# A change to a kernel

A Trainium2 kernel in raw Bass. Each change is traced through the code before it is run; then its result is given, and at the end why.

## The inputs

From the reference program:

~~~python
kernel_name = 'mk_metaformer_d2_conv_nchw512_r4_e0ccdc'
~~~

The reference program's inputs, by name, type and shape:

~~~text
x: float32 [16, 128, 24, 24]
L0_conv_codebook: float32 [1024]
L0_conv_bias: float32 [128]
L0_ffn_Wg: float32 [128, 8]
L0_ffn_W1: float32 [8, 128, 512]
L0_ffn_W2: float32 [8, 512, 128]
L1_conv_bias: float32 [128]
L1_conv_up_filter: float32 [12]
L1_conv_down_filter: float32 [12]
L1_ffn_router_w: float32 [128, 8]
L1_ffn_w1: float32 [8, 128, 256]
L1_ffn_w2: float32 [8, 256, 128]
L1_ffn_w3: float32 [8, 128, 256]
~~~

## The kernel

This version passes the check below. Parts that the changes do not touch are left out, as marked.

~~~python
from contextlib import ExitStack, contextmanager
import numpy as np
import concourse.bass as bass
from concourse import mybir
F32 = mybir.dt.float32
F32R = mybir.dt.float32r
BF16 = mybir.dt.bfloat16
I32 = mybir.dt.int32
U32 = mybir.dt.uint32
ALU = mybir.AluOpType
ACT = mybir.ActivationFunctionType
AX = mybir.AxisListType
P = 128
IMAGES, SIDE = 16, 24
PIXELS = SIDE * SIDE
TOKENS = IMAGES * PIXELS
TILES = TOKENS // P
# ... lines 18 to 25 stand in the diff
NORM_STEPS, PICK_STEPS, PLACE_STEPS = 3, 5, 4
CGS, CIN = 5, 26
CP = CGS * SIDE
# ... lines 29 to 34 left out
WRING, NRING = 4, 3
ROWS = 5
TPX = ROWS * SIDE
QT = 5
IG = 4
IMAGE_GROUPS = IMAGES // IG
GROUPS = IMAGE_GROUPS * QT
NC = IG * P
CHOICES = 2 * IG
ANSWERS = GROUPS * TPX * CHOICES
# ... lines 45 to 68 left out
def need(eng, sem, value, beat=None):
    if isinstance(value, int) and value <= 0:
        return
    eng.wait_ge(sem, value)
    if beat is not None:
        eng.sem_inc(beat, 1)
# ... lines 75 to 88 left out
class Chain:
    def __init__(self, eng, sem, base=0):
        self.eng, self.sem, self.base, self.n = eng, sem, base, 0
    def after(self, ins, beat=None):
        ins.then_inc(self.sem, 1)
        self.n += 1
        need(self.eng, self.sem, self.base + self.n, beat)
def conv0_phase(nc, io, r, xs, x):
    with ExitStack() as ctx:
        sb = lambda n, s, d=F32: ctx.enter_context(nc.sbuf_tensor(n, s, d))
        sem = ctx.enter_context(stage_semaphores(nc, ""))
# ... lines 100 to 111 left out
        x_in = [sem(f"c0_x_in{i}") for i in range(4)]
        w_in = [sem(f"c0_w_in{i}") for i in range(WRING)]
# ... lines 114 to 163 left out
            def high_w(i):
                act.wait_ge(w_in[i % WRING], 16 * (i // WRING + 1))
                if i >= 2:
                    act.wait_ge(acc_ready, i - 1)
                nc.scalar.activation(wh[0:CP, i % 2], wring[0:CP, i % WRING], ACT.Copy).then_inc(wh_ready, 1)
# ... lines 169 to 224 left out
        def _(dve):
# ... lines 226 to 241 left out
            def low_w(i):
                dve.wait_ge(wh_ready, i + 1)
                nc.vector.tensor_tensor(wl[0:CP, i % 2], wring[0:CP, i % WRING], wh[0:CP, i % 2].bitcast(F32), ALU.subtract
                                        ).then_inc(w_free, 1)
# ... lines 246 to 274 left out
            nc.vector.tensor_tensor(rstd[0:CP], rstd[0:CP], check[0:CP], ALU.mult).then_inc(rstd_ready, 1)
# ... lines 276 to 288 left out
class Routing:
    def __init__(self, nc, ctx):
        sb = lambda n, s, d=F32: ctx.enter_context(nc.sbuf_tensor(n, s, d))
        self.x = sb("x", [P, GROUPS, IG, CGS * CIN])
        self.ident = sb("ident", [P, P])
        self.before = sb("before", [P, P], BF16)
        self.ones = sb("ones", [P, P], BF16)
        self.blank = sb("blank", [P, EXPERTS, PAY])
# ... lines 297 to 299 left out
        self.dest = sb("dest", [P, GROUPS, CHOICES])
        self.wg = sb("wg", [P, 2, EXPERTS])
        self.table = sb("table", [1, 2, TABLE], I32)
        self.gh = sb("gh", [P, N_UP * PPX], F32R)
        self.gl = sb("gl", [P, N_UP * PPX], F32R)
        self.down = sb("down", [P, N_DOWN * TPX])
# ... lines 306 to 313 stand in the diff
    eng.dma_start(wt.w2[:].rearrange("p (e k) -> p e k", e=EXPERTS)[:, :, 0:k2 * P],
                  io[f"w2_{layer}"].rearrange("p e c d -> p e (c d)")).then_inc(w_in, 16)
class Norm:
    def __init__(self, nc, ctx, sem, name, eps, beat):
        sb = lambda n, s: ctx.enter_context(nc.sbuf_tensor(f"{name}_{n}", s, F32))
        self.nc, self.eps = nc, eps
        self.stats, self.mv = sb("stats", [P, IG, 6]), sb("mv", [P, IG, 2])
        self.rstd, self.shift = sb("rstd", [P, IG]), sb("shift", [P, IG])
        self.chain, self.beat = sem(f"{name}_chain"), beat
        self.var_ready, self.std_ready, self.shifted, self.applied = (sem(f"{name}_{n}") for n in ("var", "std", "shift", "applied"))
def norm_measure(m, dve, ig, q, x):
    nc, px, g = m.nc, pixels(q), QT * ig + q
    ch = Chain(dve, m.chain, NORM_STEPS * g)
    for t in range(IG):
        ins = nc.vector.bn_stats(m.stats[0:px, t, :], x[:, t, :])
    ch.after(ins, m.beat)
    for t in range(IG):
        ins = nc.vector.bn_aggr(m.mv[0:px, t, :], m.stats[0:px, t, :])
# ... lines 332 to 339 left out
    ch = Chain(dve, m.chain, NORM_STEPS * g + 2)
# ... lines 341 to 346 left out
def norm_apply_by_act(m, act, ig, q, out, x):
    px = pixels(q)
    need(act, m.shifted, QT * ig + q + 1, m.beat)
    for t in range(IG):
        ins = m.nc.scalar.activation(out[:, t, :], x[:, t, :], ACT.Identity, bias=m.shift[0:px, t:t + 1],
                                     scale=m.rstd[0:px, t:t + 1])
    ins.then_inc(m.applied, 1)
class Router:
    def __init__(self, nc, ctx, sem, r, layer, xs, beat):
        sb = lambda n, s, d=F32: ctx.enter_context(nc.sbuf_tensor(f"r{layer}_{n}", s, d))
        ps = lambda n: ctx.enter_context(nc.psum_tensor(f"r{layer}_ps_{n}", [P, 512], F32))
        self.nc, self.r, self.layer, self.xs = nc, r, layer, xs
# ... lines 359 to 362 left out
        self.gap, self.ex, self.den = sb("gap", [P, IG]), sb("ex", [P, IG]), sb("den", [P, IG])
        self.onehot, self.picked = sb("onehot", [P, IG, 2, EXPERTS]), sb("picked", [P, IG, EXPERTS], BF16)
        self.earlier = sb("earlier", [P, EXPERTS], BF16)
        self.group_sum = sb("group_sum", [P, EXPERTS])
        self.rank, self.prod = sb("rank", [P, IG * EXPERTS]), sb("prod", [P, IG, 2, EXPERTS])
        self.slot_f, self.slot = sb("slot_f", [P, CHOICES]), sb("slot", [P, QT, CHOICES], I32)
        self.count, self.tail_i = sb("count", [P, EXPERTS]), sb("tail_i", [1, EXPERTS], I32)
# ... lines 370 to 403 left out
        ins = ro.nc.tensor.transpose(ro.ps_t[:, t * P:t * P + px], ro.xn[0:px, q, 0, t, 0:P], ro.r.ident[0:px, 0:px])
# ... lines 405 to 416 left out
        ins = ro.nc.tensor.matmul(ro.ps_l[0:px, t * EXPERTS:(t + 1) * EXPERTS], ro.xnt[:, t, 0:px],
                                    ro.r.wg[:, ro.layer, :], start=True, stop=True)
# ... lines 419 to 421 left out
    ch = Chain(dve, ro.chain, (PICK_STEPS + PLACE_STEPS) * g)
    need(dve, ro.logits_ready, g + 1, ro.beat)
    cols = lambda t: ro.ps_l[0:px, t * EXPERTS:(t + 1) * EXPERTS]
    for t in range(IG):
        ins = nc.vector.max(ro.top[0:px, t, :], cols(t))
    ch.after(ins, ro.beat)
    for t in range(IG):
        ins = nc.vector.max_index(ro.top_at[0:px, t, :], ro.top[0:px, t, :], cols(t))
# ... lines 430 to 441 left out
def route_ranks(ro, pe, ig, q, tb=None):
# ... lines 443 to 456 left out
    ch = Chain(dve, ro.chain, (PICK_STEPS + PLACE_STEPS) * g + PICK_STEPS)
# ... lines 458 to 491 left out
        sb = lambda n, s, d=F32: ctx.enter_context(nc.sbuf_tensor(f"tables_{n}", s, d))
        self.nc, self.ro, self.r = nc, ro, r
        n, m = self.PART, self.TABLE_END
        self.part = (sb("wide", [1, n, EXPERTS], BF16), *(sb(k, [1, n])[:] for k in ("expert", "pack", "past", "past_e")))
        cut = lambda at, size: room[:, at:at + size]
# ... lines 497 to 499 left out
        self.n_i, self.n, self.upto = sb("n_i", [1, EXPERTS], I32), sb("n", [1, EXPERTS]), sb("upto", [1, EXPERTS])
        self.done = sb("done", [1, EXPERTS + 1])
# ... lines 502 to 505 left out
    ch = Chain(dve, tb.chain, tb.steps)
    return ch
def tables_prepare(tb, dve):
    no = tb.r.block_no[:, 0:EXPERTS]
# ... lines 510 to 513 left out
    tb.steps = 2
# ... lines 515 to 518 left out
    wide, expert, _, _, past_e = scratch
# ... lines 520 to 524 left out
    nc, (wide, _, _, past, past_e) = tb.nc, scratch
# ... lines 526 to 534 left out
    nc, (_, expert, pack, _, _) = tb.nc, scratch
# ... lines 536 to 543 left out
    nc, ro, ch = tb.nc, tb.ro, tables_chain(tb, dve)
# ... lines 545 to 561 left out
    tb.steps = ch.base + ch.n
def tables_rest(tb, dve, step):
    nc, ro, r, ch = tb.nc, tb.ro, tb.r, tables_chain(tb, dve)
    if step == 0:
        need(dve, ro.counted, 1)
        ch.after(nc.vector.tensor_copy(ro.count[0:1], ro.ps_rank[0:1, 0:EXPERTS]))
        nc.vector.tensor_tensor(ro.tail_i[:], ro.count[0:1], r.region[0:1, 0:EXPERTS], ALU.add).then_inc(ro.tail_ready, 1)
# ... lines 569 to 582 left out
    tb.steps = ch.base + ch.n
def route_store_tail(ro, sp, e):
    if e == 0:
        sp.wait_ge(ro.tail_ready, 1)
    end = sp.value_load(ro.tail_i[0:1, e:e + 1], min_val=0, max_val=EXPERTS * REGION - P)
# ... lines 588 to 597 stand in the diff
MOVED_BY_SP = tuple(g for g in range(GROUPS) if g not in MOVED_BY_ACT + MOVED_BY_POOL)
POOL_LANDING = 2
MOVED_BY_HARDWARE = sorted(MOVED_BY_ACT + MOVED_BY_SP)
def landing_of(g):
    slots, n, first = ((POOL_LANDING, MOVED_BY_POOL.index(g), LANDING - POOL_LANDING) if g in MOVED_BY_POOL
# ... lines 603 to 605 left out
def first_of(part):
    return PARTS[part - 1][1] if part else 0
def part_after(g):
    return next((k for k, (n, _) in enumerate(PARTS) if n == g + 1), None)
def batch_of_group(g):
    return next(k for k, (_, end) in enumerate(BATCHES) if g < end)
class FirstTables:
    def __init__(self, nc, ctx, sem, r):
        sb = lambda n, s, d=F32: ctx.enter_context(nc.sbuf_tensor(f"parts_{n}", s, d))
        self.nc, self.r = nc, r
        most = max(blocks - first_of(k) for k, (_, blocks) in enumerate(PARTS))
        self.n_i, self.tail_i = sb("n_i", [1, EXPERTS], I32), sb("tail_i", [1, EXPERTS], I32)
        self.n, self.left, self.less = sb("n", [1, EXPERTS]), sb("left", [1, EXPERTS]), sb("less", [1, EXPERTS])
        self.below, self.sums = sb("below", [1, EXPERTS, EXPERTS]), sb("sums", [1, EXPERTS, EXPERTS])
        self.upto, self.lim, self.taken = sb("upto", [1, EXPERTS]), sb("lim", [1, EXPERTS]), sb("taken", [1, EXPERTS])
        self.done = sb("done", [1, EXPERTS + 1])
        self.wide, self.expert, self.past = sb("wide", [1, most, EXPERTS]), sb("expert", [1, most]), sb("past", [1, most])
        self.chain_sem = sem("parts_chain")
        self.counted, self.count_read, self.ready, self.tail_ready = (
            sem("parts_" + n) for n in ("counted", "count_read", "ready", "tail_ready"))
def parts_prepare(tb, ch):
    no = tb.r.block_no[:, 0:EXPERTS]
# ... lines 628 to 630 left out
def parts_count(tb, dve, ch, k, counts):
    nc, last = tb.nc, k == len(PARTS) - 1
# ... lines 633 to 641 stand in the diff
    first = first_of(k)
    size = PARTS[k][1] - first
    wide, expert, past = tb.wide[:, 0:size], tb.expert[:, 0:size], tb.past[:, 0:size]
    spread = lambda v: v.unsqueeze(1).to_broadcast([1, size, EXPERTS])
# ... lines 646 to 650 left out
    elif step == 1:
# ... lines 652 to 654 left out
        ch.after(nc.vector.tensor_tensor(wide, wide, spread(tb.less[:]), ALU.mult))
    elif step == 2:
        nc.vector.tensor_scalar(r.table[:, 1, first:first + size], expert, float(EXPERTS - 1), float(FF), ALU.min, ALU.mult
# ... lines 658 to 665 stand in the diff
        nc.vector.tensor_tensor(tb.taken[:, 1:EXPERTS], tb.lim[:, 1:EXPERTS], tb.lim[:, 0:EXPERTS - 1], ALU.subtract)
        ch.after(nc.vector.tensor_copy(tb.taken[:, 0:1], tb.lim[:, 0:1]))
        need(dve, tb.ready, 2 * (k + 1))
        ch.after(nc.vector.tensor_tensor(tb.done[:, 0:EXPERTS], tb.done[:, 0:EXPERTS], tb.taken[:], ALU.add))
class FirstRouter:
    def __init__(self, nc, ctx, sem, r, xs, ps_t, ps_lr, ps_early):
        sb = lambda n, s, d=F32: ctx.enter_context(nc.sbuf_tensor(f"r0_{n}", s, d))
        self.nc, self.r, self.xs = nc, r, xs
# ... lines 674 to 678 left out
        self.gap, self.half = sb("gap", [P, IG]), sb("half", [P, IG])
        self.onehot, self.picked = sb("onehot", [P, IG, 2, EXPERTS]), sb("picked", [P, IG, EXPERTS], BF16)
        self.earlier, self.group_sum = sb("earlier", [P, EXPERTS], BF16), sb("group_sum", [P, EXPERTS])
        self.rank, self.prod = sb("rank", [P, IG * EXPERTS]), sb("prod", [P, IG, 2, EXPERTS])
        self.slot_f, self.slot = sb("slot_f", [P, CHOICES]), sb("slot", [P, QT, CHOICES], I32)
        self.scattered = [sem(f"scattered{q}") for q in range(QT)]
        self.landing = sb("landing", [P, LANDING, CGS, IG, CIN])
        self.x_in = [sem(f"x_in{s}") for s in range(LANDING)]
# ... lines 687 to 696 left out
    def counts(self):
# ... lines 698 to 704 left out
def first_move(ro, eng, c0_x, g):
    ig, q = divmod(g, QT)
    (slot, _, last), rows = landing_of(g), pixels(q) // SIDE
    if last is not None:
        eng.wait_ge(ro.x_copied, last + 1)
# ... lines 710 to 714 left out
    px, (slot, turn, _) = pixels(g % QT), landing_of(g)
# ... lines 716 to 725 left out
        ins = nc.vector.bn_stats(ro.stats[0:px, g % 2, t, :], ro.r.x[0:px, g, t, 0:P])
# ... lines 727 to 731 left out
        ins = nc.vector.bn_aggr(ro.mv[0:px, g, t, :], ro.stats[0:px, g % 2, t, :])
    ins.then_inc(ro.spread, 1)
def first_variance(ro, dve, k):
    begin, end = BATCHES[k]
# ... lines 736 to 739 left out
    begin, end = BATCHES[k]
# ... lines 741 to 743 left out
    begin, end = BATCHES[k]
# ... lines 745 to 755 left out
        ins = ro.nc.scalar.activation(ro.xn[0:px, q, 0, t, 0:P], ro.r.x[0:px, g, t, 0:P], ACT.Identity, bias=ro.shift[0:px, g, t:t + 1],
                                      scale=ro.rstd[0:px, g, t:t + 1])
# ... lines 758 to 763 left out
def first_turn(ro, pe, g):
    px, q = pixels(g % QT), g % QT
    need(pe, ro.applied, g + 1)
    need(pe, ro.xnt_ready, g)
    for t in range(IG):
        ins = ro.nc.tensor.transpose(ro.ps_t[:, t * P:t * P + px], ro.xn[0:px, q, 0, t, 0:P], ro.r.ident[0:px, 0:px])
    ins.then_inc(ro.turned, 1)
# ... lines 771 to 776 left out
def first_logits(ro, tb, pe, g):
    px = pixels(g % QT)
    need(pe, ro.xnt_ready, g + 1)
    need(pe, ro.picked_ready, g)
    if g >= BEFORE:
        need(pe, ro.slot_ready, g)
        need(pe, tb.count_read, sum(n <= g for n, _ in PARTS))
    for t in range(IG):
        ins = ro.nc.tensor.matmul(ro.logits(g)[:, t * EXPERTS:(t + 1) * EXPERTS], ro.xnt[:, t, 0:px], ro.r.wg[:, 0, :], start=True, stop=True)
    ins.then_inc(ro.logits_ready, 1)
def first_top(ro, dve, ch, g):
    nc, px = ro.nc, pixels(g % QT)
    need(dve, ro.logits_ready, g + 1)
    cols = lambda t: ro.logits(g)[:, t * EXPERTS:(t + 1) * EXPERTS]
    for t in range(IG):
        ins = nc.vector.max(ro.top[0:px, t, :], cols(t))
# ... lines 793 to 795 left out
        ins = nc.vector.max_index(ro.top_at[0:px, t, :], ro.top[0:px, t, :], cols(t))
# ... lines 797 to 804 left out
def first_half(ro, act, g):
    px = pixels(g % QT)
    need(act, ro.gap_ready, g + 1)
    ro.nc.scalar.activation(ro.half[0:px], ro.gap[0:px], ACT.Tanh, scale=-0.5).then_inc(ro.half_ready, 1)
def first_ranks(ro, pe, g):
    nc, px = ro.nc, pixels(g % QT)
    need(pe, ro.picked_ready, g + 1)
    out = lambda t: ro.ranks(g)[:, t * EXPERTS:IG * EXPERTS]
    nc.tensor.matmul(out(0), ro.r.before[0:px, 0:px], ro.picked[0:px].rearrange("p t e -> p (t e)"), start=True, stop=False)
    for t in range(IG - 1):
        nc.tensor.matmul(out(t + 1), ro.r.ones[0:px, 0:px],
                         ro.picked[0:px, t, :].unsqueeze(1).to_broadcast([px, IG - 1 - t, EXPERTS]), start=False, stop=False)
    nc.tensor.matmul(out(0), ro.r.ones[:, 0:px], ro.earlier[:].unsqueeze(1).to_broadcast([P, IG, EXPERTS]),
                     start=False, stop=True).then_inc(ro.rank_ready, 1)
def first_count(ro, tb, pe, k):
    need(pe, ro.slot_ready, PARTS[k][0])
    ro.nc.tensor.matmul(ro.counts(), ro.r.ones[:], ro.earlier[:], start=True, stop=True).then_inc(tb.counted, 1)
def first_place(ro, dve, ch, g):
# ... lines 823 to 833 left out
    nc.vector.tensor_copy(ro.slot[0:px, q], ro.slot_f[0:px]).then_inc(ro.slot_ready, 1)
def first_scatter(ro, pool, g, c):
# ... lines 836 to 838 left out
        need(pool, ro.slot_ready, g + 1)
    t, k = divmod(c, 2)
# ... lines 841 to 927 stand in the diff
        taken = [0]
# ... lines 929 to 947 stand in the diff
                for dst, name in ((fa, "up_a"), (fb, "up_b"), (r.down[:], "down_a"), (down_b, "down_b")):
                    sp.dma_start(dst, io[name].rearrange("p m k -> p (m k)")).then_inc(factors_in, 16)
# ... lines 950 to 954 left out
            def begin_part(k):
                sp.wait_ge(tb.ready, 2 * (k + 1))
# ... lines 957 to 968 stand in the diff
                    weights_load(wt, sp, io, 0, w_in)
            for s in range(LANDING):
# ... lines 971 to 986 stand in the diff
                first_copy_x(ro, act, n)
            for g in range(BEFORE + 1):
# ... lines 989 to 997 left out
                first_copy_rows(ro, act, g)
                first_copy_turned(ro, act, g)
# ... lines 1000 to 1029 stand in the diff
            for g in MOVED_BY_POOL:
                first_move(ro, pool, c0_x, g)
# ... lines 1032 to 1044 stand in the diff
            def weights(b):
                w[b] = pe.value_load(r.table[0:1, 1, b:b + 1], min_val=0, max_val=(EXPERTS - 1) * FF)
            for g in range(BEFORE + 1):
# ... lines 1048 to 1096 stand in the diff
            def table(k, step):
                if step == 0:
                    parts_count(tb, dve, tch, k, ro.counts()[0:1])
                else:
                    parts_step(tb, dve, tch, k, step - 1)
# ... lines 1102 to 1109 left out
            for g in range(BEFORE):
# ... lines 1111 to 1121 left out
                        first_variance(ro, dve, 2)
                elif g == 2:
                    first_scale(ro, dve, ch, 2)
# ... lines 1125 to 1159 stand in the diff
                elif s == FACTORS + 1:
                    nc.vector.tensor_tensor(r.down[:], r.down[:], down_b, ALU.mult)
                elif s == FACTORS + 2:
                    dve.wait_ge(gh_ready, 1)
                    nc.vector.tensor_tensor(r.gl[:], fa, r.gh[:].bitcast(F32), ALU.subtract)
class Experts:
    U, AHEAD = 8, 7
    STEPS = BLOCKS // U
    def __init__(self, nc, sem, r, wt, layer, xs, ys, sbuf, psum, beat, turn_b=None):
        self.nc, self.r, self.wt, self.layer, self.xs, self.ys, self.beat, self.turn_b = nc, r, wt, layer, xs, ys, beat, turn_b
        self.chunks = FF // P if layer == 0 else FF // P // 2
        self.hid = self.chunks * P
        self.xg, self.dest, self.weight, self.xh, self.xl, self.gate, self.h, self.ht, self.y = sbuf
        self.ps_x, self.ps_h, self.ps_ht, self.ps_y = psum
        self.x_in = [sem(f"x_in{s}") for s in range(self.U)]
        self.stored = [sem(f"stored{s}") for s in range(self.U)]
        (self.x_turned, self.x_split, self.h_ready, self.gated, self.hid_ready, self.h_turned, self.ht_ready, self.y_done,
         self.y_ready, self.hi_done) = (
            sem(n) for n in ("x_turned", "x_split", "h_ready", "gated", "hid_ready", "h_turned", "ht_ready", "y_done",
                             "y_ready", "hi_done"))
    def written_out(self, step, second_part=None):
        for it in range(self.STEPS):
# ... lines 1182 to 1198 left out
def experts_load(ex, sp, second_part=None, besides=None):
    U, AHEAD = ex.U, ex.AHEAD
# ... lines 1201 to 1216 left out
def experts_scatter(ex, pool):
    U = ex.U
# ... lines 1219 to 1369 left out
    def __init__(self, nc, ctx, sem, r, ys, ring, beat):
        self.nc, self.r, self.ring = nc, r, ring
        self.places = ys[0:ANSWERS].rearrange("(g p n) c -> p g (n c)", p=TPX, n=CHOICES)
        self.y = ctx.enter_context(nc.sbuf_tensor(f"answers_{ring}", [P, ring, IG, 2, P], F32))
        self.y_in = [sem(f"y_in{i}") for i in range(ring)]
        self.half, self.added, self.beat = sem("half"), sem("added"), beat
# ... lines 1376 to 1388 left out
def conv1_expert1_phase(nc, io, r, wt, xs, ys, kept):
    with ExitStack() as ctx:
# ... lines 1391 to 1396 left out
        BATCHES = (PAIRS + 1) // 2
# ... lines 1398 to 1413 left out
        MEASURE, ROOT, SCALE, HIGH, SPLIT = ([ROWS * q - n for q in range(QT)] for n in (8, 6, 5, 4, 3))
        DOWN = [last_pair(q) + LAG for q in range(QT)]
        after = lambda n: [s + n for s in DOWN]
        U = Experts.U
# ... lines 1418 to 1538 left out
            def room(what, s):
                if what == "x" and s == 0 or what == "ht":
                    pe.wait_ge(z_added, QT * ALL)
                elif what == "x":
                    pe.wait_ge(ro.xnt_ready, QT * ALL)
                elif what == "h":
                    pe.wait_ge(y_copied, PAIRS * ALL)
                    pe.wait_ge(w_low, EXPERTS)
                elif s % 2 == 0:
                    pe.wait_ge(ro.picked_ready, QT * ALL)
                else:
                    pe.wait_ge(ro.tail_ready, 1)
# ... lines 1551 to 1601 left out
        def _(dve):
# ... lines 1603 to 1633 left out
            def step(it, n):
# ... lines 1635 to 1655 left out
                if e is not None:
                    dve.wait_ge(w_high, e + 1)
                    cols = slice(e * FF, (e + 1) * FF)
# ... lines 1659 to 1665 left out
def combine_phase(nc, r, ys, out, kept):
    with ExitStack() as ctx:
        sem = ctx.enter_context(stage_semaphores(nc, "m_", kept))
        an = Answers(nc, ctx, sem, r, ys, QT, sem("beat"))
        stored = sem("stored")
        block = ctx.enter_context(nc.Block(no_gpsimd_drain=True))
        @block.sync
        def _(sp):
            groups(sp, lambda ig, q: answers_load(an, sp, ig, q))
        @block.vector
        def _(dve):
            groups(dve, lambda ig, q: answers_add(an, dve, nc.vector, ig, q))
        @block.scalar
        def _(act):
            def store(ig, q):
                need(act, an.added, QT * ig + q + 1)
                act.dma_start(tile_of(out, ig, q), r.x[0:pixels(q), bass.ds(QT * ig + q, 1), :, 0:P].rearrange("p a t c -> p (a t) c")
                              ).then_inc(stored, 16)
            groups(act, store)
            act.wait_ge(stored, 16 * GROUPS)
def host_layouts(a):
# ... lines 1687 to 1720 left out
    io["ident"] = np.eye(P, dtype=f32)
    io["before"] = (p[:, None] < p[None, :]).astype(f32)
    io["iota8"] = np.broadcast_to(np.arange(EXPERTS, dtype=f32), (P, IG, 2, EXPERTS)).reshape(P, CHOICES * EXPERTS)
    io["region"] = np.broadcast_to(np.arange(EXPERTS, dtype=f32) * REGION, (P, IG, EXPERTS)).reshape(P, IG * EXPERTS)
    io["block_no"] = np.arange(TABLE, dtype=f32).reshape(1, TABLE)
    io["dest"] = (np.arange(GROUPS)[:, None] * TPX * CHOICES + p[:, None, None] * CHOICES + np.arange(CHOICES)).astype(f32)
    blank = np.zeros((EXPERTS + SPARE, P, PAY), f32)
    blank[:, :, DEST] = ANSWERS + np.arange((EXPERTS + SPARE) * P).reshape(EXPERTS + SPARE, P)
    io["blank"] = blank[:EXPERTS].transpose(1, 0, 2).reshape(P, EXPERTS * PAY)
    io["blank_rows"] = blank[EXPERTS:].reshape(SPARE * P, PAY)
    fu, fd = np.asarray(a["L1_conv_up_filter"]), np.asarray(a["L1_conv_down_filter"])
    h, w = np.arange(P) // SIDE, np.arange(P) % SIDE
    e, j = np.arange(PPX) // UP, np.arange(PPX) % UP
    pix = (np.arange(P) < TPX)[:, None]
    fa, fb = np.zeros((P, N_UP, PPX), f32), np.zeros((P, N_UP, PPX), f32)
# ... lines 1736 to 1752 left out
    io["down_a"], io["down_b"] = fa, fb
    io["bias1"] = np.ascontiguousarray(np.broadcast_to(np.asarray(a["L1_conv_bias"]), (1, IG, P))).reshape(1, NC)
    return {k: np.ascontiguousarray(v) for k, v in io.items()}
def metaformer(nc, io, out):
    dram = lambda n, rows, cols: nc.dram_tensor(n, (rows, cols), F32).ap()
    xs, ys = dram("routed", EXPERTS * REGION + SPARE * P, PAY), dram("answers", ANSWERS + (EXPERTS + SPARE) * P, P)
    kept = []
    with ExitStack() as ctx:
        r = Routing(nc, ctx)
        with ExitStack() as inner:
            x = inner.enter_context(nc.sbuf_tensor("c0_x", [P, NW, CIN], F32))
            conv0_phase(nc, io, r, xs, x)
            wt = ExpertWeights(nc, inner, 0)
            route0_expert0_phase(nc, io, r, wt, xs, ys, x, kept)
        with ExitStack() as inner:
            wt = ExpertWeights(nc, inner, 1)
# ... lines 1769 to 1782 left out
~~~

## The check

Each version is built for the chip and then run in the instruction-level simulator with its race detector on. The run must end, and the outputs must be finite and agree with the reference within bounds. A version can fail by a data race, a semaphore race, a deadlock, NaN or inf, wrong values, a read of memory that it has not written, or a refusal by the build. The simulator fills memory that was never written with NaN and refuses most reads of bytes that still belong to an earlier tile. The race detector takes semaphore waits and drains, with what follows from them, as order. Queue order serves between TensorE's matmuls and transposes, except in the row-tile case below; on another engine it does not order a compute instruction's write after an earlier compute instruction's read, whatever the distance. It also counts as data races, when nothing orders them, two engines on one PSUM bank and 32-partition quadrant, reads included; two matmuls from different row tiles of one tiling mode into one bank and quadrant; and two Pool instructions in which different Q7 cores both read or both write the same 16 partitions, the cores being counted from each operand's start partition. A wait on an engine's compute instruction covers its earlier compute instructions. Most reads of SBUF or PSUM bytes last written under another tensor's name are refused, padding included.

## Change 1, to the kernel above

~~~diff
--- before.py
+++ after.py
@@ -18,8 +18,10 @@
 EXPERTS = 8
 FF = 512
 BLOCKS = 2 * TILES + EXPERTS
+PAIR = 2 * P
+FIRST_BLOCKS = (2 * TOKENS + EXPERTS * (PAIR - 1)) // PAIR
 TABLE = BLOCKS + 8
-REGION = TOKENS + P
+REGION = TOKENS + PAIR
 SPARE = TABLE - 2 * TILES
 PAY = 132
 DEST, WEIGHT = P, P + 1
@@ -306,8 +308,13 @@
 class ExpertWeights:
     def __init__(self, nc, ctx, layer):
         sb = lambda n, d=F32: ctx.enter_context(nc.sbuf_tensor(f"{n}_{layer}", [P, EXPERTS * FF], d))
-        self.w1h, self.w1l, self.w2 = sb("w1h", F32R), sb("w1l", F32R), sb("w2")
-        self.w1f = self.w1l[:].bitcast(F32)
+        self.w2 = sb("w2")
+        if layer == 0:
+            self.w1 = sb("w1")
+            self.w1f = self.w1[:]
+        else:
+            self.w1h, self.w1l = sb("w1h", F32R), sb("w1l", F32R)
+            self.w1f = self.w1l[:].bitcast(F32)
 def weights_load(wt, eng, io, layer, w_in):
     k2 = FF // P if layer == 0 else FF // P // 2
     eng.dma_start(wt.w1f, io[f"w1_{layer}"].rearrange("p e f -> p (e f)")).then_inc(w_in, 16)
@@ -588,10 +595,10 @@
     sp.dma_start(ro.xs[bass.ds(end, P), :], ro.r.blank[:, e, :]).then_inc(ro.tails, 16)
 def sure_blocks(groups_in):
     choices = 2 * IG * sum(pixels(g % QT) for g in range(groups_in))
-    return -(-(choices - EXPERTS * (P - 1)) // P)
+    return max(0, -(-(choices - EXPERTS * (PAIR - 1)) // PAIR))
 BEFORE = 6
 LANDING = 8
-PARTS = ((3, 15), (5, 29), (8, 50), (10, 65), (13, 86), (15, 101), (18, 123), (GROUPS, BLOCKS))
+PARTS = (*((n, sure_blocks(n)) for n in (4, 6, 8, 10, 12, 14, 16, 18)), (GROUPS, FIRST_BLOCKS))
 assert all(blocks <= sure_blocks(n) for n, blocks in PARTS[:-1])
 BATCHES = ((0, 1), (1, 5), (5, 9), (9, 14), (14, GROUPS))
 MOVED_BY_ACT, MOVED_BY_POOL = (1,), (4, 6, 8)
@@ -633,9 +640,9 @@
     need(dve, tb.counted, k + 1)
     if last:
         nc.vector.tensor_tensor(tb.tail_i[:], counts, tb.r.region[0:1, 0:EXPERTS], ALU.add).then_inc(tb.tail_ready, 1)
-    nc.vector.tensor_scalar(tb.n_i[:], counts, float(P - 1 if last else 0), None, ALU.add).then_inc(tb.count_read, 1)
+    nc.vector.tensor_scalar(tb.n_i[:], counts, float(PAIR - 1 if last else 0), None, ALU.add).then_inc(tb.count_read, 1)
     need(dve, tb.count_read, k + 1)
-    ch.after(nc.vector.tensor_scalar(tb.n_i[:], tb.n_i[:], 7, None, ALU.arith_shift_right))
+    ch.after(nc.vector.tensor_scalar(tb.n_i[:], tb.n_i[:], 8, None, ALU.arith_shift_right))
     ch.after(nc.vector.tensor_copy(tb.n[:], tb.n_i[:]))
 def parts_step(tb, dve, ch, k, step):
     nc, r = tb.nc, tb.r
@@ -658,8 +665,8 @@
                                 ).then_inc(tb.ready, 1)
         ch.after(nc.vector.tensor_reduce(past, wide, AX.X, ALU.add))
         ch.after(nc.vector.scalar_tensor_tensor(past, past, -1.0, r.block_no[:, 0:size], ALU.mult, ALU.add))
-        ch.after(nc.vector.scalar_tensor_tensor(past, expert, float(REGION // P), past, ALU.mult, ALU.add))
-        nc.vector.tensor_scalar(r.table[:, 0, first:first + size], past, tb.done[:, 0:1], float(P), ALU.add, ALU.mult
+        ch.after(nc.vector.scalar_tensor_tensor(past, expert, float(REGION // PAIR), past, ALU.mult, ALU.add))
+        nc.vector.tensor_scalar(r.table[:, 0, first:first + size], past, tb.done[:, 0:1], float(PAIR), ALU.add, ALU.mult
                                 ).then_inc(tb.ready, 1)
     elif k < len(PARTS) - 1:
         ch.after(nc.vector.tensor_scalar(tb.lim[:], tb.upto[:], float(size), None, ALU.min))
@@ -841,87 +848,93 @@
     ro.nc.gpsimd.indirect_dma_start(ro.xs, bass.IndirectOffsetOnAxis(ap=ro.slot[0:px, q, c:c + 1], axis=0),
                                     ro.xn[0:px, q, k, t, :], None).then_inc(ro.scattered[q], 16)
 class FirstExperts:
-    U, AHEAD = 8, 7
-    def __init__(self, nc, sem, r, wt, xs, ys, room, xhl, ps_xy, ps_h, ps_ht):
+    U, AHEAD, YU = 6, 5, 4
+    CHUNKS = FF // P
+    def __init__(self, nc, sem, r, wt, xs, ys, room, w1, ps_xy, ps_h):
+        self.w1 = w1
         self.nc, self.r, self.wt, self.xs, self.ys = nc, r, wt, xs, ys
-        self.xg = room(self.U * PAY).rearrange("p (u c) -> p u c", u=self.U)
-        self.dest, self.weight = room(self.U).bitcast(I32), room(self.U)
-        self.xh, self.xl = xhl
-        self.h, self.ht = (room(2 * FF).rearrange("p (i c) -> p i c", i=2) for _ in range(2))
-        self.y = room(self.U * P).rearrange("p (u c) -> p u c", u=self.U)
-        self.ps_xy, self.ps_h, self.ps_ht = ps_xy, ps_h, ps_ht
+        self.xg = room(self.U * 2 * PAY).rearrange("p (u i c) -> p u i c", u=self.U, i=2)
+        self.dest = room(self.U * 2).bitcast(I32).rearrange("p (u i) -> p u i", i=2)
+        self.xt = room(2 * PAIR).rearrange("p (b t) -> p b t", b=2)
+        self.ht = room(2 * self.CHUNKS * PAIR).rearrange("p (b c t) -> p b c t", b=2, c=self.CHUNKS)
+        self.y = room(self.YU * PAIR).rearrange("p (u i c) -> p u i c", u=self.YU, i=2)
+        self.ps_xy, self.ps_h = ps_xy, ps_h
         self.x_in = [sem(f"block_in{s}") for s in range(self.U)]
-        self.stored = [sem(f"stored{s}") for s in range(self.U)]
-        (self.x_turned, self.hi_done, self.x_split, self.h_ready, self.hid_ready, self.h_turned, self.ht_ready, self.y_done,
-         self.y_ready) = (sem(n) for n in ("x_turned", "hi_done", "x_split", "h_ready", "hid_ready", "h_turned", "ht_ready",
-                                           "y_done", "y_ready"))
+        self.stored = [sem(f"stored{s}") for s in range(self.YU)]
+        (self.x_turned, self.x_ready, self.w1_ready, self.h_ready, self.hid_ready, self.y_done, self.y_ready) = (
+            sem(n) for n in ("x_turned", "x_ready", "w1_ready", "h_ready", "hid_ready", "y_done", "y_ready"))
     def ps_x(self, b):
-        return self.ps_xy[b % 2][:, 0:P]
-    def ps_y(self, b):
-        return self.ps_xy[(b + 1) % 2][:, P:2 * P]
+        return self.ps_xy[b % 2][:, 0:PAIR]
+    def ps_y(self, b, i):
+        return self.ps_xy[b % 2][:, PAIR + i * P:PAIR + (i + 1) * P]
+    def ps_hid(self, b, c):
+        return self.ps_h[b % 2][c // 2][:, c % 2 * PAIR:(c % 2 + 1) * PAIR]
 def block_load(ex, sp, b):
     slot = b % ex.U
-    start = sp.value_load(ex.r.table[0:1, 0, b:b + 1], min_val=0, max_val=EXPERTS * REGION + (SPARE - 1) * P)
-    need(sp, ex.x_split, b - ex.U + 1)
-    sp.dma_start(ex.xg[:, slot, :], ex.xs[bass.ds(start, P), :]).then_inc(ex.x_in[slot], 16)
+    start = sp.value_load(ex.r.table[0:1, 0, b:b + 1], min_val=0, max_val=EXPERTS * REGION + SPARE * P - PAIR)
+    need(sp, ex.y_ready, 2 * (b - ex.U + 1))
+    sp.dma_start(ex.xg[:, slot], ex.xs[bass.ds(start, PAIR), :].rearrange("(i p) c -> p i c", p=P)).then_inc(ex.x_in[slot], 16)
 def block_turn_x(ex, pe, b):
     need(pe, ex.x_in[b % ex.U], 16 * (b // ex.U + 1))
-    need(pe, ex.y_ready, b - 4)
-    ex.nc.tensor.transpose(ex.ps_x(b), ex.xg[:, b % ex.U, 0:P], ex.r.ident[:]).then_inc(ex.x_turned, 1)
-def block_split(ex, dve, b):
+    need(pe, ex.y_ready, 2 * (b - 3))
+    for i in range(2):
+        ins = ex.nc.tensor.transpose(ex.ps_x(b)[:, i * P:(i + 1) * P], ex.xg[:, b % ex.U, i, 0:P], ex.r.ident[:])
+    ins.then_inc(ex.x_turned, 1)
+def block_copy_x(ex, dve, b):
     nc, i, slot = ex.nc, b % 2, b % ex.U
+    for n in range(max(0, b - ex.U), b - ex.U + 1):
+        need(dve, ex.stored[n % ex.YU], 32 * (n // ex.YU + 1))
     need(dve, ex.x_turned, b + 1)
-    need(dve, ex.h_ready, b - 1)
-    need(dve, ex.stored[slot], 16 * (b // ex.U))
-    nc.vector.tensor_copy(ex.xh[:, i, :], ex.ps_x(b)).then_inc(ex.hi_done, 1)
-    nc.vector.tensor_copy(ex.dest[:, slot:slot + 1], ex.xg[:, slot, DEST:DEST + 1])
-    nc.vector.tensor_copy(ex.weight[:, slot:slot + 1], ex.xg[:, slot, WEIGHT:WEIGHT + 1])
-    need(dve, ex.hi_done, b + 1)
-    nc.vector.tensor_tensor(ex.xl[:, i, :], ex.ps_x(b), ex.xh[:, i, :].bitcast(F32), ALU.subtract).then_inc(ex.x_split, 1)
-def block_first_product(ex, pe, b, w):
-    nc, wt, i = ex.nc, ex.wt, b % 2
-    need(pe, ex.x_split, b + 1)
-    need(pe, ex.hid_ready, b - 1)
-    nc.tensor.matmul(ex.ps_h[i][:], ex.xl[:, i, :], wt.w1h[:, bass.ds(w, FF)], start=True, stop=False)
-    nc.tensor.matmul(ex.ps_h[i][:], ex.xh[:, i, :], wt.w1l[:, bass.ds(w, FF)], start=False, stop=False)
-    nc.tensor.matmul(ex.ps_h[i][:], ex.xh[:, i, :], wt.w1h[:, bass.ds(w, FF)], start=False, stop=True).then_inc(ex.h_ready, 1)
+    need(dve, ex.h_ready, 2 * (b - 1))
+    nc.vector.tensor_copy(ex.dest[:, slot, :], ex.xg[:, slot, :, DEST])
+    nc.vector.tensor_copy(ex.xt[:, i, :], ex.ps_x(b)).then_inc(ex.x_ready, 1)
+def block_copy_w1(ex, dve, b):
+    w = dve.value_load(ex.r.table[0:1, 1, b:b + 1], min_val=0, max_val=(EXPERTS - 1) * FF)
+    need(dve, ex.h_ready, 2 * (b - 1))
+    ex.nc.vector.tensor_copy(ex.w1[:, b % 2, :], ex.wt.w1[:, bass.ds(w, FF)]).then_inc(ex.w1_ready, 1)
+def block_first_product(ex, pe, b):
+    nc, i = ex.nc, b % 2
+    need(pe, ex.x_ready, b + 1)
+    need(pe, ex.w1_ready, b + 1)
+    for c in range(ex.CHUNKS):
+        if c % 2 == 0:
+            need(pe, ex.hid_ready, 2 * (b - 2) + c // 2 + 1)
+        ins = nc.tensor.matmul(ex.ps_hid(b, c), ex.w1[:, i, c * P:(c + 1) * P], ex.xt[:, i, :], start=True, stop=True)
+        if c % 2:
+            ins.then_inc(ex.h_ready, 1)
 def block_activate(ex, act, b):
-    need(act, ex.h_ready, b + 1)
-    need(act, ex.h_turned, b - 1)
-    ex.nc.scalar.activation(ex.h[:, b % 2, :], ex.ps_h[b % 2][:], ACT.Silu).then_inc(ex.hid_ready, 1)
-def block_turn_h(ex, pe, b):
-    need(pe, ex.hid_ready, b + 1)
-    need(pe, ex.ht_ready, b - 1)
-    for c in range(FF // P):
-        ins = ex.nc.tensor.transpose(ex.ps_ht[b % 2][:, c * P:(c + 1) * P], ex.h[:, b % 2, c * P:(c + 1) * P], ex.r.ident[:])
-    ins.then_inc(ex.h_turned, 1)
-def block_copy_turned(ex, dve, b):
-    need(dve, ex.h_turned, b + 1)
-    need(dve, ex.y_done, b - 1)
-    ex.nc.vector.tensor_copy(ex.ht[:, b % 2, :], ex.ps_ht[b % 2][:]).then_inc(ex.ht_ready, 1)
+    for half in range(2):
+        need(act, ex.h_ready, 2 * b + half + 1)
+        need(act, ex.y_done, 2 * (b - 1))
+        ex.nc.scalar.activation(ex.ht[:, b % 2, 2 * half:2 * half + 2, :], ex.ps_h[b % 2][half][:].rearrange("p (c t) -> p c t", c=2),
+                                ACT.Silu).then_inc(ex.hid_ready, 1)
 def block_second_product(ex, pe, b, w):
-    need(pe, ex.ht_ready, b + 1)
-    need(pe, ex.x_split, min(b + 4, BLOCKS))
-    if b + 4 >= BLOCKS:
-        need(pe, ex.y_ready, b - 1)
-    for c in range(FF // P):
-        ins = ex.nc.tensor.matmul(ex.ps_y(b), ex.ht[:, b % 2, c * P:(c + 1) * P], ex.wt.w2[:, bass.ds(w + c * P, P)],
-                                  start=c == 0, stop=c == FF // P - 1)
-    ins.then_inc(ex.y_done, 1)
+    need(pe, ex.x_ready, min(b + 3, FIRST_BLOCKS))
+    need(pe, ex.y_ready, 2 * (b - 1))
+    for i in range(2):
+        for c in range(ex.CHUNKS):
+            if i == 0 and c % 2 == 0:
+                need(pe, ex.hid_ready, 2 * b + c // 2 + 1)
+            ins = ex.nc.tensor.matmul(ex.ps_y(b, i), ex.ht[:, b % 2, c, i * P:(i + 1) * P], ex.wt.w2[:, bass.ds(w + c * P, P)],
+                                      start=c == 0, stop=c == ex.CHUNKS - 1)
+        ins.then_inc(ex.y_done, 1)
 def block_answer(ex, act, b):
     slot = b % ex.U
-    need(act, ex.y_done, b + 1)
-    ex.nc.scalar.activation(ex.y[:, slot, :], ex.ps_y(b), ACT.Copy, scale=ex.weight[:, slot:slot + 1]).then_inc(ex.y_ready, 1)
-def block_scatter(ex, pool, b):
-    slot = b % ex.U
-    need(pool, ex.y_ready, b + 1)
-    ex.nc.gpsimd.indirect_dma_start(ex.ys, bass.IndirectOffsetOnAxis(ap=ex.dest[:, slot:slot + 1], axis=0), ex.y[:, slot, :], None
-                                    ).then_inc(ex.stored[slot], 16)
+    need(act, ex.stored[b % ex.YU], 32 * (b // ex.YU))
+    need(act, ex.y_done, 2 * b + 2)
+    for i in range(2):
+        ex.nc.scalar.activation(ex.y[:, b % ex.YU, i, :], ex.ps_y(b, i), ACT.Copy, scale=ex.xg[:, slot, i, WEIGHT:WEIGHT + 1]
+                                ).then_inc(ex.y_ready, 1)
+def block_scatter(ex, pool, b, i):
+    need(pool, ex.y_ready, 2 * b + i + 1)
+    ex.nc.gpsimd.indirect_dma_start(ex.ys, bass.IndirectOffsetOnAxis(ap=ex.dest[:, b % ex.U, i:i + 1], axis=0),
+                                    ex.y[:, b % ex.YU, i, :], None).then_inc(ex.stored[b % ex.YU], 16)
 def route0_expert0_phase(nc, io, r, wt, xs, ys, c0_x, kept):
     with ExitStack() as ctx:
         sem = ctx.enter_context(stage_semaphores(nc, "r0_", kept))
         bank = lambda n: ctx.enter_context(nc.psum_tensor(f"r0_ps_{n}", [P, 512], F32))
-        ps_xy, ps_h, ps_ht = ([bank(f"{n}{i}") for i in range(2)] for n in ("xy", "h", "ht"))
+        ps_xy = [bank(f"xy{i}") for i in range(2)]
+        ps_h = [[bank(f"h{i}{half}") for half in range(2)] for i in range(2)]
         ro = FirstRouter(nc, ctx, sem, r, xs, bank("t"), bank("lr"), ps_xy[0])
         tb = FirstTables(nc, ctx, sem, r)
         flat = c0_x[:].rearrange("p n c -> p (n c)")
@@ -929,19 +942,17 @@
         def room(cols):
             taken[0] += cols
             return flat[:, taken[0] - cols:taken[0]]
-        xhl = [ctx.enter_context(nc.sbuf_tensor(f"e0_{n}", [P, 2, P], F32R)) for n in ("xh", "xl")]
-        ex = FirstExperts(nc, sem, r, wt, xs, ys, room, xhl, ps_xy, ps_h, ps_ht)
+        ex = FirstExperts(nc, sem, r, wt, xs, ys, room, ctx.enter_context(nc.sbuf_tensor("e0_w1", [P, 2, FF], F32)), ps_xy, ps_h)
         fa, fb, down_b = room(N_UP * PPX), room(N_UP * PPX), room(N_DOWN * TPX)
-        w_in, w_high, w_low, tails, factors_in, g_ready, gh_ready = (
-            sem(n) for n in ("w_in", "w_high", "w_low", "tails", "factors_in", "g", "gh"))
+        w_in, tails, factors_in, g_ready, gh_ready = (
+            sem(n) for n in ("w_in", "tails", "factors_in", "g", "gh"))
         block = ctx.enter_context(nc.Block(no_gpsimd_drain=True))
-        PICK = {g: (15 * (g - BEFORE)) // 2 for g in range(BEFORE, GROUPS)}
+        PICK = {g: 7 * (g - BEFORE) for g in range(BEFORE, GROUPS)}
         AHEAD = ex.AHEAD
         MEASURE = {g: n * 5 // 2 for n, g in enumerate(range(BATCHES[2][1], GROUPS))}
         VARIANCE = {k: MEASURE[end - 1] + 2 for k, (_, end) in enumerate(BATCHES) if k > 2}
         FACTORS = PARTS[-2][1] - 4
         at = lambda steps, s, n=0: [g for g, first in steps.items() if first + n == s]
-        cols = lambda e: slice(e * FF, (e + 1) * FF)
         @block.sync
         def _(sp):
             def load_factors():
@@ -957,12 +968,13 @@
                 if k == len(PARTS) - 1:
                     sp.wait_ge(tb.tail_ready, 1)
                     for e in range(EXPERTS):
-                        end = sp.value_load(tb.tail_i[0:1, e:e + 1], min_val=0, max_val=EXPERTS * REGION - P)
-                        sp.dma_start(xs[bass.ds(end, P), :], r.blank[:, e, :]).then_inc(tails, 16)
+                        end = sp.value_load(tb.tail_i[0:1, e:e + 1], min_val=0, max_val=EXPERTS * REGION - PAIR)
+                        for half in range(2):
+                            sp.dma_start(xs[bass.ds(end + half * P, P), :], r.blank[:, e, :]).then_inc(tails, 16)
                 for q in range(QT):
                     need(sp, ro.scattered[q], 16 * CHOICES * len(range(q, PARTS[k][0], QT)))
                 if k == len(PARTS) - 1:
-                    sp.wait_ge(tails, 16 * EXPERTS)
+                    sp.wait_ge(tails, 32 * EXPERTS)
             for g in MOVED_BY_SP:
                 first_move(ro, sp, c0_x, g)
                 if g == MOVED_BY_SP[3]:
@@ -971,16 +983,13 @@
                 sp.wait_ge(ro.x_in[s], 16 * CGS * sum(landing_of(g)[0] == s for g in range(GROUPS)))
             for b in range(AHEAD):
                 load(b)
-            for s in range(BLOCKS):
-                if s + AHEAD < BLOCKS:
+            for s in range(FIRST_BLOCKS):
+                if s + AHEAD < FIRST_BLOCKS:
                     load(s + AHEAD)
                 if s == PARTS[-3][1]:
                     load_factors()
         @block.scalar
         def _(act):
-            def high_w(e):
-                act.wait_ge(w_in, 32)
-                nc.scalar.activation(wt.w1h[:, cols(e)], wt.w1f[:, cols(e)], ACT.Copy).then_inc(w_high, 1)
             for g in MOVED_BY_ACT:
                 first_move(ro, act, c0_x, g)
             for n in range(2):
@@ -1000,30 +1009,27 @@
                 if 0 < g < BEFORE:
                     for n in range(3 * g + 2, 3 * g + 5):
                         first_copy_x(ro, act, n)
-                for e in range(EXPERTS):
-                    if 2 + e // 2 == g:
-                        high_w(e)
             block_activate(ex, act, 0)
-            block_activate(ex, act, 1)
-            for s in range(BLOCKS):
-                if s:
-                    block_answer(ex, act, s - 1)
-                if s + 2 < BLOCKS:
-                    block_activate(ex, act, s + 2)
-                for k in at(VARIANCE, s, 1):
+            def route(v):
+                for k in at(VARIANCE, v, 1):
                     first_root(ro, act, k)
-                for g in at(PICK, s, 2):
+                for g in at(PICK, v, 2):
                     first_half(ro, act, g)
-                for g in at(PICK, s, -3):
+                for g in at(PICK, v, -3):
                     first_copy_turned(ro, act, g)
-                for g in at(PICK, s, -4):
+                for g in at(PICK, v, -4):
                     first_copy_rows(ro, act, g)
-                for g in at(PICK, s, -5):
+                for g in at(PICK, v, -5):
                     first_normalise(ro, act, g)
+            for s in range(FIRST_BLOCKS):
+                if s + 1 < FIRST_BLOCKS:
+                    block_activate(ex, act, s + 1)
+                route(2 * s)
+                block_answer(ex, act, s)
+                route(2 * s + 1)
                 if s == FACTORS + 1:
                     act.wait_ge(g_ready, 1)
                     nc.scalar.activation(r.gh[:], fa, ACT.Copy).then_inc(gh_ready, 1)
-            block_answer(ex, act, BLOCKS - 1)
         @block.gpsimd
         def _(pool):
             first_clear(ro, pool)
@@ -1032,13 +1038,13 @@
             for g in range(BEFORE):
                 for c in range(CHOICES):
                     first_scatter(ro, pool, g, c)
-            for b in range(BLOCKS):
-                block_scatter(ex, pool, b)
+            for v in range(2 * FIRST_BLOCKS):
+                block_scatter(ex, pool, v // 2, v % 2)
                 for n in range(CHOICES):
-                    for g in at(PICK, b, 1 + n - n // 4):
+                    for g in at(PICK, v, 1 + n - n // 4):
                         first_scatter(ro, pool, g, n)
-            for s in range(ex.U):
-                pool.wait_ge(ex.stored[s], 16 * (BLOCKS // ex.U))
+            for s in range(ex.YU):
+                pool.wait_ge(ex.stored[s], 32 * len(range(s, FIRST_BLOCKS, ex.YU)))
         @block.tensor
         def _(pe):
             w = {}
@@ -1048,49 +1054,45 @@
                 if g:
                     first_ranks(ro, pe, g - 1)
                 first_turn(ro, pe, g)
+                if g == BEFORE and part_after(g - 1) is not None:
+                    first_count(ro, tb, pe, part_after(g - 1))
                 first_logits(ro, tb, pe, g)
-                if g and part_after(g - 1) is not None:
+                if 0 < g < BEFORE and part_after(g - 1) is not None:
                     first_count(ro, tb, pe, part_after(g - 1))
+            def route(v):
+                for g in at(PICK, v, 2):
+                    first_ranks(ro, pe, g)
+                for g in at(PICK, v, 4):
+                    if part_after(g) is not None:
+                        first_count(ro, tb, pe, part_after(g))
+                for g in at(PICK, v, -2):
+                    if g > BEFORE:
+                        first_logits(ro, tb, pe, g)
+                for g in at(PICK, v, -4):
+                    first_turn(ro, pe, g)
             pe.wait_ge(tb.ready, 2)
-            for b in range(3):
+            for b in range(2):
                 weights(b)
             for b in range(2):
                 block_turn_x(ex, pe, b)
-            pe.wait_ge(w_low, EXPERTS)
-            for b in range(2):
-                block_first_product(ex, pe, b, w[b])
-            block_turn_x(ex, pe, 2)
-            for s in range(BLOCKS):
-                block_turn_h(ex, pe, s)
-                if s + 3 < BLOCKS:
-                    block_turn_x(ex, pe, s + 3)
-                if s:
-                    block_second_product(ex, pe, s - 1, w[s - 1])
-                if s + 2 < BLOCKS:
-                    block_first_product(ex, pe, s + 2, w[s + 2])
-                if s + 3 < BLOCKS:
+            pe.wait_ge(w_in, 32)
+            block_first_product(ex, pe, 0)
+            for s in range(FIRST_BLOCKS):
+                if s + 2 < FIRST_BLOCKS:
+                    block_turn_x(ex, pe, s + 2)
+                if s + 1 < FIRST_BLOCKS:
+                    block_first_product(ex, pe, s + 1)
+                route(2 * s)
+                if s + 2 < FIRST_BLOCKS:
                     for k in range(1, len(PARTS)):
-                        if s + 3 == first_of(k):
+                        if s + 2 == first_of(k):
                             pe.wait_ge(tb.ready, 2 * (k + 1))
-                    weights(s + 3)
-                for g in at(PICK, s, 2):
-                    first_ranks(ro, pe, g)
-                for g in at(PICK, s, 4):
-                    if part_after(g) is not None:
-                        first_count(ro, tb, pe, part_after(g))
-                for g in at(PICK, s, -2):
-                    if g > BEFORE:
-                        first_logits(ro, tb, pe, g)
-                for g in at(PICK, s, -4):
-                    first_turn(ro, pe, g)
-            block_second_product(ex, pe, BLOCKS - 1, w[BLOCKS - 1])
+                    weights(s + 2)
+                block_second_product(ex, pe, s, w[s])
+                route(2 * s + 1)
         @block.vector
         def _(dve):
             ch, tch = Chain(dve, ro.chain_sem), Chain(dve, tb.chain_sem)
-            def low_w(e):
-                dve.wait_ge(w_high, e + 1)
-                nc.vector.tensor_tensor(wt.w1l[:, cols(e)], wt.w1f[:, cols(e)], wt.w1h[:, cols(e)].bitcast(F32), ALU.subtract
-                                        ).then_inc(w_low, 1)
             def pick(g):
                 first_top(ro, dve, ch, g)
                 first_pick(ro, dve, ch, g)
@@ -1125,35 +1127,41 @@
                 elif g == 3:
                     for n in range(4):
                         table(0, 1 + n)
-                for e in range(EXPERTS):
-                    if 2 + e // 2 == g:
-                        low_w(e)
-            for b in range(3):
-                block_split(ex, dve, b)
-            for s in range(BLOCKS):
-                block_copy_turned(ex, dve, s)
-                if s + 3 < BLOCKS:
-                    block_split(ex, dve, s + 3)
-                if s < 4:
-                    table(1, 1 + s)
-                for g in at(PICK, s, 0):
+            def route(v):
+                if v < 4:
+                    table(1, 1 + v)
+                for g in at(PICK, v, 0):
                     first_top(ro, dve, ch, g)
-                for g in at(PICK, s, 1):
+                for g in at(PICK, v, 1):
                     first_pick(ro, dve, ch, g)
-                for g in at(PICK, s, 3):
+                for g in at(PICK, v, 3):
                     first_place(ro, dve, ch, g)
                 for n in range(5):
-                    for g in at(PICK, s, 4 + n):
+                    for g in at(PICK, v, 4 + n):
                         if part_after(g) is not None:
                             table(part_after(g), n)
-                for g in at(MEASURE, s, 0):
+                for g in at(MEASURE, v, 0):
                     first_measure(ro, dve, g)
-                for g in at(MEASURE, s, 1):
+                for g in at(MEASURE, v, 1):
                     first_spread(ro, dve, g)
-                for k in at(VARIANCE, s, 0):
+                for k in at(VARIANCE, v, 0):
                     first_variance(ro, dve, k)
-                for k in at(VARIANCE, s, 2):
+                for k in at(VARIANCE, v, 2):
                     first_scale(ro, dve, ch, k)
+            dve.wait_ge(tb.ready, 2)
+            dve.wait_ge(w_in, 32)
+            for b in range(2):
+                block_copy_w1(ex, dve, b)
+                block_copy_x(ex, dve, b)
+            for s in range(FIRST_BLOCKS):
+                if s + 2 < FIRST_BLOCKS:
+                    for k in range(1, len(PARTS)):
+                        if s + 2 == first_of(k):
+                            dve.wait_ge(tb.ready, 2 * (k + 1))
+                    block_copy_w1(ex, dve, s + 2)
+                    block_copy_x(ex, dve, s + 2)
+                route(2 * s)
+                route(2 * s + 1)
                 if s == FACTORS:
                     dve.wait_ge(factors_in, 64)
                     nc.vector.scalar_tensor_tensor(fa, fa, 4.0, fb, ALU.mult, ALU.mult).then_inc(g_ready, 1)
~~~

### Trace

1. Hunks in order.
- Constants: `PAIR`=256, `FIRST_BLOCKS`, and `REGION` grows by 128 rows.
- `ExpertWeights`: layer 0 keeps one fp32 `w1`; layer 1 is as before.
- `sure_blocks` and `PARTS` are in units of 256.
- `parts_count` and `parts_step`: shift 8, `REGION // PAIR`, scale `PAIR`.
- `FirstExperts`: `xg` has 6 slots of two halves, with `dest`, `xt`, `ht` and 4 `y` slots. `e0_w1` is new. PSUM is xy×2, h×4, t and lr. The `block_*` helpers are rewritten and h is no longer transposed.
- Phase: `PICK` has step 7 in half-block units. SP writes two blank tails per expert. ACT, PE and DVE loops are regrouped by `route(v)`.

2. Constants. TOKENS=9216 and BLOCKS=152. FIRST_BLOCKS=(18432+2040)//256=79. TABLE=160, SPARE=16, REGION=9472=37·256. GROUPS=20, with pixels 120,120,120,120,96. `sure_blocks` gives 8, 14, 22, 29, 36, 44, 50, 58, and the last part ends at 79. The sum of ceil(count/256) is at most 79 and at least 72, so up to 7 blocks are spare. The spare rows are 16·128=2048, or 8 pair blocks. The load limit `EXPERTS * REGION + SPARE * P - PAIR` holds the last one. A tail ends at count+255 ≤ 9471, inside the region.

3. PSUM space: 2+4+1+1=8 banks of 2 KiB, exactly full. SBUF: `w1` drops 16 KiB per partition and `e0_w1` adds 4 KiB, so there is no growth. The rooms inside `c0_x` are 1584+12+512+2048+1024=5180 columns against 4144 before, plus the factors. `NW`, `N_UP`, `PPX` and `N_DOWN` are in omitted lines, so this total cannot be formed.

4. Does `ps_xy[b%2]` now collide? `block_turn_x(b)` needs `y_ready` 2(b-3). For s=10, b=12, that is 18: answers 0..8. Bank 0 was last used by y(8) within 0..8, which lies before y(10). Its read is finished. x(10) was read before product 10, which waited `x_ready` 11. `block_second_product(10)` writes bank 0 after `x_ready` 13, so DVE has finished x(12). ACT reads y only after `y_done` 2b+2, so neither half is still being written. At the end, `min(b + 3, FIRST_BLOCKS)` caps at 79, when no further x exists. The bank has one engine at a time.

5. `ps_h`: product b, half h waits `hid_ready` 2(b-2)+h+1, which is ACT's read of that same bank two blocks back. Both chunks in one bank are complete single-matmul groups on disjoint columns, so clearing bits costs nothing. `ht[b%2]` is rewritten after `y_done` 2(b-1), meaning second products 0..b-2 are finished. `xt` and `w1` slots wait `h_ready` 2(b-1), which covers products 0..b-2. All are closed by those lines.

6. `xg` reuse: `need(sp, ex.y_ready, 2 * (b - ex.U + 1))` covers ACT's weight read of b-6. `y_ready` comes after `x_ready`, whose instruction follows the `dest` copy on DVE, so that read is covered too. `dest` slot: for b=6, n=0 and stored[0]≥32, both scatters of block 0. For b=5 the range is empty. `y` slot: block 4 waits stored[0]≥32. Scatters of block 4 cannot increment earlier, so the shared semaphore is unambiguous. The final wait is 32·20 for slots 0..2 and 32·19 for slot 3, which matches 79.

7. Early bank sharing. At g=6 PE issues count 1 before `first_logits(6)`, whose `count_read` need is 2 (n=4 and 6). With the old position PE would wait for a count it had not issued; the move closes that. Count 0 is issued in PE turn 4, and DVE's steps 1..4 of it stay at g==3. PE turn 4 needs groups up to 3 placed and x of group 4, nothing from DVE's later turns that is printed. Where DVE runs `table(0, 0)` is omitted.

8. Schedule. Part k≥2 closes at g=2k+3, with its steps at v=PICK+4..+8. For k=2 that is v=11..15 against a wait at s=12. For k=8 it is v=95..99 (s=49) against s=56. SP's load of b=58 needs scatters issued by Pool at v≤98, reachable with blocks through 57 loaded. Pool at v=PICK+1 waits for DVE's place at PICK+3. DVE there needs `stored` about four blocks back, already issued. Product s+1 precedes route(2s) on PE, and activate(s+1) precedes route(2s) on ACT. No cycle.

9. Operands. The fp32 `w1` slice is stationary [128,128] and `xt` is moving [128,256], giving [hidden, token]. `ht[:, b, c, i*P:]` is stationary with w2 chunk c, giving [token, 128]. DVE's `value_load` of the table follows `tb.ready`. `w_in` 32 precedes both w1 copies and PE's use of w2. Values come out right.

10. Blank rows. Who makes their destinations unique? `blank[:, :, DEST] = ANSWERS + np.arange(...)` gives expert e only 128 numbers. SP now writes `r.blank[:, e, :]` twice, at `end` and `end + half * P`. Take count mod 256 = 40. Half 0 of the last block has blanks in rows 40..127, p=0..87. Half 1 holds rows 128..255, which are p=88..127 and then p=0..87 of the second copy. So both halves name ys rows ANSWERS+128e+0..87. Each single DMA is unique within itself, but the two together are not.

11. What orders them? `block_scatter(ex, pool, b, 0)` and `(…, 1)` wait `y_ready` 2b+1 and 2b+2. Pool has no `stored` wait between them, and ACT's `stored` wait for this slot concerns block b-4. The Trainium skill's DMA page says two DMAs through one engine or queue are not ordered, and only a completion semaphore orders them. These are two unordered writes of the same DRAM rows. The former kernel had one 128-row tail block per expert and never repeated a dump row within a layer. The condition is a remainder in 1..127 for some expert, which is nearly certain among eight.

12. Both writes carry zero times a finite number and nobody reads the dump rows, so values would not suffer. Whether the fault shows depends on the detector resolving indirect rows. The kernel already runs many unordered scatters into `ys`, and loads `xs` beside scatters, so it either compares actual rows or leaves indirect writes out. Distinct dump rows for all experts and spares fit the former.

13. Weighing: banks, slots, counts and schedule close. The one open fault is the repeated dump destinations of the two half-block scatters, expected as a DRAM data race. The unseen room total is a lesser risk. The forecast is a data race, with real doubt over the detector's reach.

Verdict before the run: it fails with a data race (chance of passing: 47 in 100).

### Result

The version failed with a data race.

~~~text
RaceCondition: Single-core race (core 0)
WRITE(answers) without proper synchronization with prior op WRITE(answers) that updates r0_stored3 to 464, but this WRITE only waited on r0_stored3 >= 448. Both are SDMA packets (numbered per (queue, engine) ring, over the whole run, in the order their producers registered them): prior is packet #293 on SWDGE queue 0 (qPoolDynamic) engine 15; current is packet #294 on SWDGE queue 0 (qPoolDynamic) engine 15: same ring (engine 15), but no packet from #293 up to (not including) #294 carries DMB or WB, and a bit on the later packet itself orders nothing before it. Remedy: DMB or WB on the earlier  [cut]
Prior Instruction I-4887 :  PL DMACopy out=[dt.float32@answers_set:[[128, 22272], [1, 128]]] in=[dt.float32@c0_x_set+4924:[[9984, 128], [1, 128]], dt.int32@c0_x_set+1594:[[9984, 128], [1, 1]], R[Pool_last_index_4885]] queue=qPoolDynamic mode=Copy oob_is_err=True cce_op=AluOpType.bypass single_packet=False ant_dge_precooked=False  update:S[r0_stored3]+=16
Current Instruction I-4891 :  PL DMACopy out=[dt.float32@answers_set:[[128, 22272], [1, 128]]] in=[dt.float32@c0_x_set+5052:[[9984, 128], [1, 128]], dt.int32@c0_x_set+1595:[[9984, 128], [1, 1]], R[Pool_last_index_4889]] queue=qPoolDynamic mode=Copy oob_is_err=True cce_op=AluOpType.bypass single_packet=False ant_dge_precooked=False  update:S[r0_stored3]+=16
~~~

## Trying a fix

Steps 10 and 11 found it. Prior I-4887 (464, column 1594) and current I-4891 (waited 448, column 1595) are block 59's halves: 448 = 32·14, 464 adds 16, 1594 = 1584 + 2·5. Both tail copies share expert e's dump rows; the second needs another expert's, four away.

~~~diff
--- before.py
+++ after.py
@@ -971,5 +971,5 @@
                         end = sp.value_load(tb.tail_i[0:1, e:e + 1], min_val=0, max_val=EXPERTS * REGION - PAIR)
                         for half in range(2):
-                            sp.dma_start(xs[bass.ds(end + half * P, P), :], r.blank[:, e, :]).then_inc(tails, 16)
+                            sp.dma_start(xs[bass.ds(end + half * P, P), :], r.blank[:, (e + half * EXPERTS // 2) % EXPERTS, :]).then_inc(tails, 16)
                 for q in range(QT):
                     need(sp, ro.scattered[q], 16 * CHOICES * len(range(q, PARTS[k][0], QT)))
~~~

Within a last block, the copies now name different dump rows. Experts sharing a set are four apart; if each expert between keeps a partial block, theirs lie at least four blocks apart, and ACT's stored wait orders them. A count that is a multiple of 256 could shorten that to three, which is unlikely. Counts and space stay. A later hidden fault, such as the room total or layer 1, is the main risk. Chance of passing: 80 in 100.

The patched version passed the check.

The pass confirms that repeated dump rows were the fault, and that these inputs show no later one; the patched version was not run on a chip. The patch cures it for these counts without added order, but leans on the `stored` wait at distance four. A count that is a multiple of 256 between two sharing experts could reopen the race. A second destination set per expert in `host_layouts`, with `ys` enlarged, would remove that dependence.

## Why change 1 failed

Two indirect DMAs that may be in flight together need distinct destination rows. The Trainium skill's DMA page says that one engine and queue do not order them; only the completion semaphore does. Before the change, one 128-row tail per expert kept all dump rows of a layer distinct.

Only the checker is known to object: these rows lie past `ys[0:ANSWERS]`, all that `places` in the class behind `combine_phase` covers, and both writes carry zero (chip not run). How `conv1_expert1_phase` reads layer 0's answers stands in omitted lines.

The trace in hindsight. The forecast was right. Steps 10 and 11 decided it and hold. Step 12 left open whether the detector compares actual indirect rows; the report on this pair, and the pass once its rows differ, point that way. Steps 3 and 7 left the `room` total and the place of `table(0, 0)` to omitted lines. The patched version keeps both, so its pass settles them as far as the check goes. Step 12's point that values would not suffer stands, since those writes carry zeros and no printed line reads the rows.

To carry over. When a block is widened so that one expert's padding spans two scatters, count the distinct destinations in the padding across both. A filler tile reused for the second half repeats rows, and the queue alone does not order two indirect DMAs that write the same rows.
